# A change to a kernel

A Trainium2 kernel in raw Bass. Each change is traced through the code before it is run; then its result is given, and at the end why.

## The inputs

The reference program's inputs, by name, type and shape:

~~~text
x: float32 [64, 64, 128]
ctx_1024: float32 [64, 64, 128]
mask_1x1xSx1024_fk0: float32 [1, 1, 64, 128]
g_xattn: float32 [2]
g_ffn: float32 [2]
L0_xattn_positional_encoding: float32 [128, 128]
L0_xattn_content_bias: float32 [16, 8]
L0_xattn_position_bias: float32 [16, 8]
L0_xattn_Wq: float32 [128, 16, 8]
L0_xattn_Wkc: float32 [128, 16, 8]
L0_xattn_Wkp: float32 [128, 16, 8]
L0_xattn_Wv: float32 [128, 16, 8]
L0_xattn_Wo: float32 [16, 8, 128]
L0_ffn_W1: float32 [512, 128]
L0_ffn_b1: float32 [512]
L0_ffn_W2: float32 [128, 512]
L0_ffn_b2: float32 [128]
L0_ffn_scale: float32 []
L1_xattn_Wq: float32 [128, 128]
L1_xattn_Wk: float32 [128, 128]
L1_xattn_Wv: float32 [128, 128]
L1_xattn_Wo: float32 [128, 128]
L1_xattn_pre_g: float32 [128]
L1_xattn_pre_b: float32 [128]
L1_xattn_ln_g: float32 [128]
L1_xattn_ln_b: float32 [128]
L1_ffn_Wr: float32 [128, 8]
L1_ffn_br: float32 [8]
L1_ffn_W1: float32 [8, 128, 512]
L1_ffn_b1: float32 [8, 512]
L1_ffn_W2: float32 [8, 512, 128]
L1_ffn_b2: float32 [8, 128]
~~~

## The kernel

This version passes the check below. Parts that the changes do not touch are left out, as marked.

~~~python
from contextlib import ExitStack
import numpy as np
import concourse.bass as bass
from concourse import mybir
F32 = mybir.dt.float32
BF16 = mybir.dt.bfloat16
F32R = mybir.dt.float32r
U32 = mybir.dt.uint32
ALU = mybir.AluOpType
ACT = mybir.ActivationFunctionType
AX = mybir.AxisListType.X
P = 128
NSEQ, SEQ, D = 64, 64, 128
TILES = NSEQ * SEQ // P
GROUPS, GT = 8, 4
GN = NSEQ // GROUPS
GTOK = GT * P
NEG_INF = -1.0e9
EPS = 1e-5
H0, S0 = 16, 8
KEYS = 2 * SEQ
BLK = 16
NBLK = NSEQ // BLK
SCALE0 = 1.0 / float(np.sqrt(S0))
PARTS = 3
Q_PARTS = (0, 1, 2, 0, 1, 0)
K_PARTS = (0, 0, 0, 1, 1, 2)
WIN = SEQ - 1 + KEYS + 1
REV = KEYS + 1
H1, S1 = 8, 16
SCALE1 = 1.0 / float(np.sqrt(D))
# ... lines 32 to 35 left out
def layout(widths):
    at, out = 0, {}
    for name, w in widths:
        out[name] = (at, at + w)
        at += w
    return out, at
CONSTS, CONST_W = layout([
    ("ident", P), ("tokens_of_i", 2 * 512), ("sel_first", GT * 32), ("sel_second", 32),
    ("same_seq", GTOK), ("same_e", 4), ("same_r", P), ("same_seq_tok", 8), ("head_rows", H0), ("iota", NE), ("bias_on", 1), ("minus_upper", 1)])
PARAMS, PARAM_W = layout([
    ("cb", 1), ("pb", 1), ("b1_0", HC), ("pre_g", 1), ("pre_b", 1), ("b1_1", NE * HC),
    ("b2_0", D), ("ln_g", D), ("ln_b", D), ("br", NE), ("scale", 1), ("g_xattn", 2), ("g_ffn", 2)])
WEIGHTS0, WEIGHT0_W = layout([("wq", D), ("wkc", D), ("wkp", D), ("wv", D), ("pe", D)])
WEIGHTS1, WEIGHT1_W = layout([
    ("wo0", D), ("w1t", HID), ("w2t", HID), ("wq1", 2 * D), ("wk1", 2 * D), ("wv1", D), ("wo1", D), ("wr", NE)])
def constants():
# ... lines 52 to 55 left out
    put("ident", np.eye(P))
    i_of = np.repeat(np.arange(SEQ), BLK)[None, :]
    put("tokens_of_i", p % SEQ == i_of)
    col = np.arange(32)[None, :]
    put("sel_first", np.concatenate(
        [(2 * t + p // SEQ == col // 4) & (p % SEQ == 1 + 2 * (col % 4)) for t in range(GT)], 1))
    put("sel_second", (p // SEQ == col // 4 % 2) & (p % SEQ == 9 + 2 * (col % 4)))
    row = np.arange(32)[:, None]
    put("same_seq", row // 4 == np.arange(GTOK)[None, :] // SEQ)
    put("same_e", row % 4 == np.arange(4)[None, :])
    put("same_r", row // 8 == np.arange(P)[None, :] % 4)
    put("same_seq_tok", p // SEQ == np.arange(8)[None, :] // 4)
    put("head_rows", p // S0 == np.arange(H0)[None, :])
    put("bias_on", (p % 64 >= 48) & (p % 64 < 48 + PARTS))
    put("minus_upper", -1.0 * (p >= 64))
    put("iota", np.broadcast_to(np.arange(NE), (P, NE)))
    return c
class Count:
    def __init__(self, eng, sem):
        self.eng, self.sem, self.base, self.it, self.per, self.k = eng, sem, 0, 0, 0, 0
    def enter(self, it, per):
        self.base, self.it, self.per, self.k = self.base + self.k, it, per, 0
    def leave(self, rounds):
        assert self.k == self.per, (self.k, self.per)
        self.base, self.it, self.per, self.k = self.base + rounds * self.per, 0, 0, 0
    def step(self, ins):
        self.k += 1
# ... lines 83 to 89 stand in the diff
        def sem(name):
            return ctx.enter_context(nc.semaphore(name))
        psum = ctx.enter_context(nc.psum_tensor("psum", [P, 8, 512], F32))
        X = sb("X", [P, GROUPS, GTOK])
        C = sb("C", [P, GROUPS, GTOK])
# ... lines 95 to 101 stand in the diff
        rstd = sb("rstd", [P, GT])
        neg_half = sb("neg_half", [P, GT])
        eps_tile = sb("eps_tile", [P, GT])
        tanh_x = sb("tanh_x", [P, 2])
        tanh_f = sb("tanh_f", [P, 2])
        def cst(name, rows=P):
            return CST[0:rows, CONSTS[name][0]:CONSTS[name][1]]
        def prm(name, k=None):
# ... lines 110 to 113 left out
        ident = cst("ident")
        passed = sem("passed")
        def carry(eng):
            eng.sem_inc(passed, 1)
        def ln_stats(dve, count, src, ready):
            for t in range(GT):
                ins = dve.bn_stats(stats[:, t, :], src[:, t, :])
                if t == GT - 1:
                    count.step(ins)
            carry(dve)
            for t in range(GT):
                ins = dve.bn_aggr(moments[:, t, :], stats[:, t, :])
            ins.then_inc(ready, 1)
# ... lines 127 to 129 left out
        def ln_apply(dve, dst, src):
            for t in range(GT):
                ins = dve.tensor_scalar(dst[:, t, :], src[:, t, :], moments[:, t, 0:1], rstd[:, t:t + 1],
                                        ALU.subtract, ALU.mult)
            return ins
# ... lines 135 to 137 left out
        V_all = sb("V_all", [P, NSEQ, H0, S0 + 1], stack=heads_ctx)
        kp_stack = sb("kp_stack", [P, H0, WIN], BF16, heads_ctx)
        proj_ctx = ExitStack()
        WT0 = sb("WT0", [P, WEIGHT0_W], stack=proj_ctx)
        c_now = sb("c_now", [P, GT, D], stack=proj_ctx)
        refT = sb("refT", [P, GN, KEYS], stack=proj_ctx)
        qz = sb("qz", [P, GTOK], stack=proj_ctx)
        qr = sb("qr", [P, GTOK], stack=proj_ctx)
        kr = sb("kr", [P, 2 * GTOK], stack=proj_ctx)
        q_part = sb("q_part", [P, PARTS, GTOK], BF16, proj_ctx)
        k_part = sb("k_part", [P, PARTS, 2 * GTOK], BF16, proj_ctx)
        peT = sb("peT", [P, KEYS], stack=proj_ctx)
        kpT = sb("kpT", [P, KEYS], stack=proj_ctx)
        kp_r = sb("kp_r", [P, KEYS], stack=proj_ctx)
        kp_part = sb("kp_part", [P, PARTS, KEYS], BF16, proj_ctx)
        bias_rows = sb("bias_rows", [P, H0], stack=proj_ctx)
        bias_diff = sb("bias_diff", [P, 1], stack=proj_ctx)
        bp = sb("bp", [H0, KEYS], stack=proj_ctx)
        bp_part = sb("bp_part", [H0, PARTS, KEYS], BF16, proj_ctx)
# ... lines 157 to 199 left out
        with nc.Block() as block:
            @block.sync
            def _(sp):
# ... lines 203 to 207 left out
                for g in range(GROUPS):
# ... lines 209 to 212 left out
                sp.dma_start(kp_scratch.rearrange("a p r -> p a r"), kp_part[:, :, :]).then_inc(kp_stored, 16)
                sp.wait_ge(kp_stored, 16)
                sp.wait_ge(stack_zero, 1)
                kv = kp_scratch.rearrange("a (h s) r -> a s h r", s=S0)
                for half, at in ((0, 0), (64, REV)):
                    w = min(KEYS, WIN - at)
                    for row, part in enumerate(K_PARTS):
                        sp.dma_start(kp_stack[half + S0 * row:half + S0 * (row + 1), :, at:at + w],
                                     kv[part, :, :, 0:w]).then_inc(kp_stacked, 16)
                    for part in range(PARTS):
                        sp.dma_start(kp_stack[half + 48 + part:half + 49 + part, :, at:at + w],
                                     bp_part[:, part, 0:w]).then_inc(kp_stacked, 16)
                with sp.Fori(0, GROUPS) as g:
                    sp.wait_ge(q_third, g + 1)
                    for c, part in enumerate(Q_PARTS):
                        sp.dma_start(q_scratch[:, c, :, g, :], q_part[:, part, :]).then_inc(q_stored, 16)
                    sp.wait_ge(k_third, g + 1)
                    for c, part in enumerate(K_PARTS):
                        sp.dma_start(k_scratch[:, c, :, g, :], k_part[:, part, :]).then_inc(k_stored, 16)
                sp.wait_ge(q_stored, 16 * 6 * GROUPS)
                sp.wait_ge(k_stored, 16 * 6 * GROUPS)
# ... lines 234 to 236 left out
            def _(pool):
# ... lines 238 to 241 left out
                pool.memset(kp_stack[:, :, :], 0.0).then_inc(stack_zero, 1)
                pool.memset(V_all[:, :, :, :], 1.0).then_inc(v_kept, 1)
                pool.wait_ge(x_loaded, 32 * GROUPS)
                with pool.Fori(0, GROUPS) as g:
# ... lines 246 to 251 left out
                    pool.tensor_tensor(q_part[:, 2, :], qr[:, :], q_part[:, 1, :], ALU.subtract)\
                        .then_inc(q_third, 1)
                    pool.wait_ge(k_second, g + 1)
                    pool.tensor_tensor(k_part[:, 2, :], kr[:, :], k_part[:, 1, :], ALU.subtract)\
                        .then_inc(k_third, 1)
                    count.leave(GROUPS)
            @block.scalar
            def _(act):
# ... lines 260 to 262 left out
                with act.Fori(0, GROUPS) as g:
                    act.wait_ge(turned_p, 2 * g + 2)
                    act.wait_ge(v_done, g)
                    act.activation(refT[:, :, 0:SEQ], T_c.rearrange("p (n i) -> p n i", n=GN), ACT.Copy)\
# ... lines 267 to 269 left out
                    act.activation(q_part[:, 0, :], qz[:, :], ACT.Copy).then_inc(q_first, 1)
                    act.wait_ge(k_done, g + 1)
                    act.wait_ge(k_stored, 16 * 6 * g)
                    act.activation(k_part[:, 0, :], K_ps.rearrange("p a b -> p (a b)"), ACT.Copy)\
                        .then_inc(k_first, 1)
                    act.wait_ge(qr_ready, g + 1)
                    act.activation(q_part[:, 1, :], qr[:, :], ACT.Copy).then_inc(q_second, 1)
                    act.wait_ge(kr_ready, g + 1)
                    act.activation(k_part[:, 1, :], kr[:, :], ACT.Copy).then_inc(k_second, 1)
            @block.vector
            def _(dve):
# ... lines 281 to 284 left out
                count.step(dve.tensor_tensor(bias_diff[:, :], prm("pb"), prm("cb"), ALU.subtract))
                dve.tensor_scalar(bias_rows[:, :], cst("head_rows"), bias_diff[:, :], SCALE0,
                                  ALU.mult, ALU.mult).then_inc(bias_ready, 1)
# ... lines 288 to 290 left out
                def split(src, rest, part):
                    count.step(dve.tensor_copy(part[:, 0, :], src))
                    count.step(dve.tensor_tensor(rest, src, part[:, 0, :], ALU.subtract))
                    count.step(dve.tensor_copy(part[:, 1, :], rest))
                    return dve.tensor_tensor(part[:, 2, :], rest, part[:, 1, :], ALU.subtract)
                count.step(split(kpT[:, :], kp_r[:, :], kp_part))
                dve.wait_ge(bp_done, 1)
                count.step(dve.tensor_copy(bp[:, :], Q_ps[0:H0, 0:KEYS]))
                split(bp[:, :], kp_r[0:H0, :], bp_part).then_inc(kp_split, 1)
                dve.wait_ge(x_loaded, 32 * GROUPS)
                with dve.Fori(0, GROUPS) as g:
                    count.enter(g, 1)
# ... lines 303 to 309 left out
                    dve.tensor_copy(refT[:, :, SEQ:KEYS], T_x.rearrange("p (n i) -> p n i", n=GN))\
# ... lines 311 to 313 left out
                    dve.tensor_scalar(qz[:, :], Q_ps, prm("cb"), SCALE0, ALU.add, ALU.mult)\
# ... lines 315 to 317 left out
                    dve.tensor_tensor(qr[:, :], qz[:, :], q_part[:, 0, :], ALU.subtract).then_inc(qr_ready, 1)
                    dve.wait_ge(k_first, g + 1)
                    dve.wait_ge(k_third, g)
                    dve.tensor_tensor(kr[:, :], K_ps.rearrange("p a b -> p (a b)"), k_part[:, 0, :],
                                      ALU.subtract).then_inc(kr_ready, 1)
                    dve.wait_ge(v_done, g + 1)
                    dve.wait_ge(v_kept, 1)
                    dve.tensor_copy(
                        V_all[:, :, :, :].rearrange("p (g n) h s -> p g n h s", n=GN)[:, g, :, :, 0:S0]
                        .rearrange("p n h s -> p (n h) s"),
                        V_ps.rearrange("p a (n h s) -> p (a n h) s", h=H0, s=S0)).then_inc(v_kept, 1)
                    count.leave(GROUPS)
            @block.tensor
            def _(pe):
                pe.wait_ge(loaded, 48)
                pe.transpose(T_x[:, 0:P], wt0("pe"), ident).then_inc(pe_turned, 1)
# ... lines 334 to 337 left out
                pe.matmul(Q_ps[0:H0, 0:KEYS], bias_rows[:, :], kpT[:, :], start=True, stop=True)\
                  .then_inc(bp_done, 1)
                pe.wait_ge(kp_split, 1)
                with pe.Fori(0, GROUPS) as g:
                    pe.wait_ge(xn_p, g + 1)
                    pe.wait_ge(refx_ready, g)
                    for t in range(GT):
                        mm = pe.transpose(T_x[:, t * P:(t + 1) * P], xn[:, t, :], ident)
# ... lines 346 to 348 left out
                    for t in range(GT):
                        mm = pe.transpose(T_c[:, t * P:(t + 1) * P], c_now[:, t, :], ident)
# ... lines 351 to 353 left out
                    pe.matmul(Q_ps, wt0("wq"), refT[:, :, SEQ:KEYS], start=True, stop=True).then_inc(q_done, 1)
# ... lines 355 to 365 left out
        proj_ctx.close()
        att_ctx = ExitStack()
        UTOK = BLK * SEQ
        UNITS = H0 * NBLK
        ROUND = 3 * NBLK
        ROUNDS = UNITS // ROUND
        q_stack = [sb(f"q_stack{b}", [P, UTOK], BF16, att_ctx) for b in range(3)]
# ... lines 373 to 389 stand in the diff
        unit_loaded = [sem(f"unit_loaded{b}") for b in range(3)]
        window_ready = sem("window_ready")
        scored = sem("scored")
        quads_ready = sem("quads_ready")
        quads_turned = sem("quads_turned")
        max_ready = sem("max_ready")
        row_ready = [sem(f"row_ready{b}") for b in range(2)]
        shifted = sem("shifted")
# ... lines 398 to 407 stand in the diff
            return not isinstance(it, int) or 0 <= ROUND * it + k < UNITS
        def head_of(it, k):
            return (ROUND // NBLK) * it + k // NBLK
        def wait_units(eng, sem, it, k, per=1, of=1):
            done = per * ((ROUND // of) * it + (k - 1) // of + 1)
            if not isinstance(done, int) or done > 0:
                eng.wait_ge(sem, done)
        def run_steps(eng, step, rounds=ROUNDS, count=None, per=0):
            for k in range(-3, 1):
                step(0, k)
            with eng.Fori(0, rounds) as it:
                if count:
                    count.enter(it, per)
                for k in range(1, ROUND + 1):
                    step(it, k)
                if count:
                    count.leave(rounds)
            for k in range(1, UNITS - ROUND * rounds):
                step(rounds, k)
        with nc.Block() as block:
            @block.sync
            def _(sp):
# ... lines 430 to 432 left out
                def load_unit(it, k):
                    h, blk, b = head_of(it, k), k % NBLK, k % 3
                    for half, shift in ((0, 0), (64, 1)):
                        sp.dma_start(q_stack[b][half:half + 48, 0:UTOK - shift],
                                     qv[h, :, blk * UTOK + shift:(blk + 1) * UTOK]).then_inc(unit_loaded[b], 16)
                    sp.dma_start(k_stack[b][0:48, :], kv[h, :, blk * 2 * UTOK:(blk + 1) * 2 * UTOK])\
                      .then_inc(unit_loaded[b], 16)
                for n in range(3):
                    load_unit(0, n)
                def step(it, k):
                    if is_unit(it, k + 2):
                        b = k % 2
# ... lines 445 to 471 stand in the diff
                    if is_unit(it, k + 1):
                        wait_units(act, shifted, it, k + 2)
                        wait_units(act, values_done, it, k)
# ... lines 475 to 487 stand in the diff
                count.step(dve.tensor_copy(mask_high[:, :], neg_mask[:, :]))
                dve.scalar_tensor_tensor(out=mask2[:, :], in0=mask_high[:, :].bitcast(F32), scalar=cst("minus_upper"),
                                         in1=neg_mask[:, :], op0=ALU.mult, op1=ALU.add).then_inc(mask_ready, 1)
                def step(it, k):
                    if is_unit(it, k + 3):
                        wait_units(dve, scored, it, k + 4)
                        dve.tensor_reduce(max_quads[(k + 3) % 2][:, :],
                                          S_ps[(k + 3) % 3].rearrange("p a (b c) -> p (a b) c", c=32), AX, ALU.max,
                                          apply_transpose=True).then_inc(quads_ready, 1)
                    if is_unit(it, k + 2):
                        b = k % 2
# ... lines 499 to 522 stand in the diff
                pe.wait_ge(stack_set, 6)
                def scores(it, k):
                    b, wnd = k % 3, window[k // NBLK % 3]
                    sv = S_ps[b].rearrange("p a (i n) -> p a i n", n=BLK)
                    qn = q_stack[b][0:64, :].rearrange("p (n a i) -> p n a i", n=BLK, a=2)
                    qi = q_stack[b][:, :].rearrange("p (n i) -> p i n", n=BLK)
                    wait_units(pe, exp_done, it, k - 2)
                    for a in range(2):
# ... lines 531 to 533 left out
                    for n in range(BLK):
                        for a in range(2):
                            pe.matmul(sv[:, a, :, n], k_stack[b][:, n * KEYS:(n + 1) * KEYS], qn[:, n, a, :],
                                      start=False, stop=False, skip_group_check=True)
                    if k % NBLK == 0:
                        pe.wait_ge(window_ready, head_of(it, k) + 1)
                    for i in range(SEQ):
                        mm = pe.matmul(sv[:, i // 32, i % 32, :], wnd[:, SEQ - 1 - i:SEQ - 1 - i + KEYS], qi[:, i, :],
                                       start=False, stop=False, skip_group_check=True)
                    mm.then_inc(scored, 1)
                def step(it, k):
# ... lines 545 to 551 stand in the diff
                                           start=False, stop=True, skip_group_check=True)
                        mm.then_inc(shifted, 1)
                    if is_unit(it, k + 2):
                        wait_units(pe, quads_ready, it, k + 3)
# ... lines 556 to 567 stand in the diff
        heads_ctx.close()
        W1E = sb("W1E", [P, NE, HID])
        W2E = sb("W2E", [P, NE, HC, D])
# ... lines 571 to 577 stand in the diff
        odd1 = sb("odd1", [P, GN, 4], stack=ffn_ctx)
        odd2 = sb("odd2", [P, GN, 4], stack=ffn_ctx)
        up = sb("up", [32, GTOK], stack=ffn_ctx)
        even1 = sb("even1", [32, 4, P], stack=ffn_ctx)
        masked2 = sb("masked2", [32, GT * P], stack=ffn_ctx)
        picked2 = sb("picked2", [32, GT, 32], stack=ffn_ctx)
        even2 = sb("even2", [32, GT, 4, 32], stack=ffn_ctx)
        hT = sb("hT", [P, HC, GTOK], stack=ffn_ctx)
# ... lines 586 to 592 stand in the diff
        scale_col = prm("scale")
# ... lines 594 to 599 stand in the diff
                sp.wait_ge(experts_loaded, 48)
# ... lines 601 to 619 stand in the diff
                        act.wait_ge(F["h_done"], HC * g + e + 1)
                        act.activation(hT[:, e, :], psum[:, 5 + e % 2, :], ACT.Gelu, bias=prm("b1_0", e))\
                           .then_inc(F["h_ready"], 1)
                    act.wait_ge(F["low_turned"], g + 1)
                    act.activation(lowT[:, :], psum[0:32, 4, :], ACT.Copy).then_inc(F["lowT_ready"], 1)
            @block.vector
# ... lines 626 to 633 stand in the diff
                       .then_inc(F["x1_ready"], 1)
                    dve.wait_ge(F["x1_ready"], g + 1)
                    ln_stats(dve, count, x1, F["stats_f"])
                    dve.wait_ge(F["rstd_f"], g + 1)
                    dve.wait_ge(F["stats_f"], g + 1)
                    ln_apply(dve, xn, x1).then_inc(F["xn_f"], 1)
                    dve.wait_ge(F["xT_ready"], g + 1)
                    xv = xT[:, :].rearrange("p (n i) -> p n i", n=GN)
                    dve.tensor_copy(odd1[:, :, :], xv[:, :, 2:10:2])
                    dve.tensor_copy(odd2[:, :, :], xv[:, :, 10:18:2]).then_inc(F["odd_ready"], 1)
                    dve.wait_ge(F["even_picked"], g + 1)
                    dve.tensor_tensor(
                        even1[:, :, :], psum[0:32, 2, 0:P].rearrange("p (o a) -> p o a", o=1).broadcast_to([32, 4, P]),
                        same_e.rearrange("p (e o) -> p e o", o=1).broadcast_to([32, 4, P]), ALU.mult)\
                       .then_inc(F["even1_ready"], 1)
                    count.step(dve.tensor_tensor(
                        tiles(masked2[:, :]), tiles(psum[0:32, 3, :]),
                        cst("same_r", 32).rearrange("p (o a) -> p o a", o=1).broadcast_to([32, GT, P]), ALU.mult))
                    count.step(dve.tensor_reduce(picked2[:, :, :].rearrange("p t a -> p (t a)"),
                                                 masked2[:, :].rearrange("p (c r) -> p c r", r=4), AX, ALU.add))
                    dve.tensor_tensor(
                        even2[:, :, :, :],
                        picked2[:, :, :].rearrange("p t (o a) -> p t o a", o=1).broadcast_to([32, GT, 4, 32]),
                        same_e.rearrange("p (u e o) -> p u e o", o=1, u=1).broadcast_to([32, GT, 4, 32]), ALU.mult)\
                       .then_inc(F["even2_ready"], 1)
                    dve.wait_ge(F["up_done"], g + 1)
                    dve.scalar_tensor_tensor(out=up[:, :], in0=psum[0:32, 4, :], scalar=scale_col[0:32, :],
                                             in1=cst("same_seq", 32), op0=ALU.mult, op1=ALU.mult)\
                       .then_inc(F["up_ready"], 1)
                    dve.wait_ge(F["low_done"], g + 1)
                    dve.scalar_tensor_tensor(
                        out=low[:, :, :], in0=psum[:, 1, 0:P].rearrange("p (c e) -> p c e", e=8), scalar=scale_col,
                        in1=cst("same_seq_tok").rearrange("p (o e) -> p o e", o=1).broadcast_to([P, GT * HC, 8]),
                        op0=ALU.mult, op1=ALU.mult).then_inc(F["low_ready"], 1)
                    dve.wait_ge(F["ffn_done"], g + 1)
                    count.step(dve.tensor_tensor(
                        fin[:, :, :], tiles(psum[:, 7, :]),
                        prm("b2_0").rearrange("p (o d) -> p o d", o=1).broadcast_to([P, GT, D]), ALU.add))
                    count.step(dve.scalar_tensor_tensor(
                        out=tiles(X[:, g, :]), in0=fin[:, :, :], scalar=tanh_f[:, 0:1], in1=x1[:, :, :],
                        op0=ALU.mult, op1=ALU.add))
                    count.leave(GROUPS)
# ... lines 676 to 686 stand in the diff
                        mm = pe.matmul(psum[:, 1, t * P:(t + 1) * P], oT[:, t * P:(t + 1) * P], wt1("wo0"),
                                       start=True, stop=True)
                    mm.then_inc(F["y_done"], 1)
                    pe.wait_ge(F["xn_f"], g + 1)
                    for t in range(GT):
                        mm = pe.transpose(psum[:, 0, t * P:(t + 1) * P], xn[:, t, :], ident)
                    mm.then_inc(F["x_turned"], 1)
# ... lines 694 to 700 left out
                    mm.then_inc(F["even_picked"], 1)
# ... lines 702 to 727 left out
                    for t in range(GT):
                        mm = pe.transpose(psum[0:32, 4, t * P:(t + 1) * P],
                                          low[:, HC * t:HC * t + HC, :].rearrange("p c e -> p (c e)"), ident)
# ... lines 731 to 738 left out
        ffn_ctx.close()
        a1_ctx = ExitStack()
        x2 = sb("x2", [P, GT, D], stack=a1_ctx)
        c2 = sb("c2", [P, GT, D], stack=a1_ctx)
        xm = sb("xm", [P, GT, D], stack=a1_ctx)
        cn = sb("cn", [P, GT, D], stack=a1_ctx)
        qnT = sb("qnT", [P, GTOK], stack=a1_ctx)
        knT = sb("knT", [P, GTOK], stack=a1_ctx)
        cT = sb("cT", [P, GTOK], stack=a1_ctx)
        q1 = sb("q1", [P, 2, GTOK], stack=a1_ctx)
        k1 = sb("k1", [P, 2, GTOK], stack=a1_ctx)
        v1 = sb("v1", [P, GT, 2, D], stack=a1_ctx)
        s1 = [sb(f"s1_{b}", [P, 4, 2, SEQ], stack=a1_ctx) for b in range(2)]
        e1 = [sb(f"e1_{b}", [P, 4, 2, SEQ], stack=a1_ctx) for b in range(2)]
# ... lines 753 to 756 left out
        o1 = sb("o1", [P, GT, D], stack=a1_ctx)
        on = sb("on", [P, GT, D], stack=a1_ctx)
        onT = sb("onT", [P, GTOK], stack=a1_ctx)
        gl = sb("gl", [P, GT, D], stack=a1_ctx)
# ... lines 761 to 764 left out
        with nc.Block() as block:
            @block.gpsimd
            def _(pool):
                count = Count(pool, A["pool_1"])
                with pool.Fori(0, GROUPS) as g:
                    count.enter(g, 4)
# ... lines 771 to 775 left out
                    count.leave(GROUPS)
            @block.scalar
            def _(act):
                with act.Fori(0, GROUPS) as g:
# ... lines 780 to 783 left out
                    act.activation(cT[:, :], psum[:, 2, :], ACT.Copy).then_inc(A["cT_ready"], 1)
# ... lines 785 to 787 left out
                    for a in range(2):
                        act.wait_ge(A["q_done1"], 2 * g + a + 1)
                        act.activation(q1[:, a, :], psum[:, 3, :], ACT.Copy, scale=SCALE1).then_inc(A["q_ready1"], 1)
                        act.wait_ge(A["k_done1"], 2 * g + a + 1)
                        act.activation(k1[:, a, :], psum[:, 4, :], ACT.Copy).then_inc(A["k_ready1"], 1)
                    act.wait_ge(A["v_done1"], g + 1)
                    act.activation(v1[:, :, :, :].rearrange("p t m d -> p (t m d)"),
                                   psum[:, 5:7, :].rearrange("p a b -> p (a b)"), ACT.Copy)\
                       .then_inc(A["v_ready1"], 1)
                    for t in range(GT + 1):
# ... lines 798 to 802 left out
                        if t >= 1:
                            act.wait_ge(A["e_turned"], GT * g + t)
                            act.wait_ge(A["o_done1"], GT * g + max(t - 2, 0))
                            act.activation(eT[(t - 1) % 2][:, :, :].rearrange("p c q -> p (c q)"),
                                           psum[:, 3 + (t - 1) % 2, :], ACT.Copy).then_inc(A["eT_ready"], 1)
                    act.wait_ge(A["on_turned"], g + 1)
                    act.activation(onT[:, :], psum[:, 0, :], ACT.Copy).then_inc(A["onT_ready"], 1)
# ... lines 810 to 813 left out
            def _(dve):
# ... lines 815 to 820 left out
                with dve.Fori(0, GROUPS) as g:
# ... lines 822 to 826 left out
                    for t in range(GT + 1):
                        if t < GT:
# ... lines 829 to 831 left out
                            for half in range(2):
                                banks = psum[:, (1, 5)[half]:(1, 5)[half] + 2, t * P:(t + 1) * P]
                                ins = dve.tensor_scalar(
# ... lines 835 to 849 left out
                    for u in range(GT):
                        for a in range(2):
                            ins = dve.tensor_tensor(
# ... lines 853 to 855 left out
                    ins.then_inc(A["o_ready1"], 1)
# ... lines 857 to 870 left out
            def _(pe):
# ... lines 872 to 875 left out
                with pe.Fori(0, GROUPS) as g:
# ... lines 877 to 893 left out
                    for t in range(GT):
                        bank, at = 5 + t // 2, (t % 2) * 2 * D
# ... lines 896 to 905 left out
                    for t in range(GT):
                        for h in range(H1):
                            r = slice(32 * (h % 4), 32 * (h % 4) + S1)
                            for m in range(2):
                                c = slice(t * P + SEQ * m, t * P + SEQ * (m + 1))
                                mm = pe.matmul(psum[64 * m:64 * m + 64, (1, 2, 5, 6)[h % 4],
                                                    t * P + SEQ * (h // 4):t * P + SEQ * (h // 4 + 1)],
                                               q1[r, h // 4, c], k1[r, h // 4, c], start=True, stop=True,
                                               tile_position=(32 * (h % 4), 64 * m))
# ... lines 915 to 964 left out
        ov = out.rearrange("(g t m) s d -> (m s) g t d", t=GT, m=2)
        NB = NE * HC
        with nc.Block() as block:
            @block.sync
            def _(sp):
                with sp.Fori(0, GROUPS // 2) as gg:
                    for b in range(2):
                        sp.wait_ge(M["res_ready"], 2 * gg + b + 1)
                        sp.dma_start(ov[:, 2 * gg + b, :, :], res[b][:, :, :]).then_inc(stored[b], 16)
                for b in range(2):
                    sp.wait_ge(stored[b], 16 * (GROUPS // 2))
# ... lines 976 to 984 left out
            def _(act):
                with act.Fori(0, GROUPS // 2) as gg:
                    for b in range(2):
                        g = 2 * gg + b
                        act.wait_ge(M["turned_e"], g + 1)
                        act.activation(x3T[b][:, :], psum[:, 0, :], ACT.Copy).then_inc(M["xT_e"], 1)
# ... lines 991 to 993 left out
                        act.activation(gT[:, :], psum[0:NE, 1, :], ACT.Copy).then_inc(M["gT_ready"], 1)
# ... lines 995 to 1001 left out
            def _(dve):
                count = Count(dve, M["dve_e"])
                with dve.Fori(0, GROUPS // 2) as gg:
                    count.enter(gg, 2 * (9 + 2 * GT - 1))
                    for b in range(2):
# ... lines 1007 to 1016 left out
                        for t in range(GT):
                            ins = dve.max(best[:, t, :], logits[:, t, :])
                        count.step(ins)
                        carry(dve)
                        for t in range(GT):
                            ins = dve.max_index(place[:, t, :], best[:, t, :], logits[:, t, :])
                        count.step(ins)
                        count.step(dve.tensor_copy(placef[:, :, :], place[:, :, :]))
                        dve.tensor_tensor(both[:, :], best[:, :, 1], best[:, :, 0], ALU.subtract)\
# ... lines 1026 to 1028 left out
                        count.step(dve.reciprocal(weight[:, 0, :], weight[:, 1, :]))
                        count.step(dve.tensor_tensor(weight[:, 1, :], second[:, :], weight[:, 0, :], ALU.mult))
                        for t in range(GT):
                            for n in range(2):
                                ins = dve.tensor_scalar(pick[:, n, :], cst("iota"), placef[:, t, n:n + 1],
                                                        weight[:, n, t:t + 1], ALU.is_equal, ALU.mult)
                            count.step(ins)
                            ins = dve.tensor_tensor(gates[b][:, t, :], pick[:, 0, :], pick[:, 1, :], ALU.add)
                            if t < GT - 1:
                                count.step(ins)
                        ins.then_inc(M["gates_done"], 1)
# ... lines 1040 to 1042 left out
                        for e in range(NE + 1):
# ... lines 1044 to 1050 left out
                            if e >= 1:
# ... lines 1052 to 1054 left out
                                for t in range(GT):
                                    ins = dve.scalar_tensor_tensor(
                                        out=acc[b][:, t, :], in0=psum[:, 6 + u % 2, t * P:(t + 1) * P],
                                        scalar=gates[b][:, t, u:u + 1], in1=acc[b][:, t, :],
                                        op0=ALU.mult, op1=ALU.add)
                                ins.then_inc(M["added"], 1)
                        dve.wait_ge(M["added"], NE * g + NE)
                        dve.wait_ge(stored[b], 16 * gg)
                        dve.scalar_tensor_tensor(out=res[b][:, :, :], in0=acc[b][:, :, :], scalar=tanh_f[:, 1:2],
                                                 in1=tiles(X[:, g, :]), op0=ALU.mult, op1=ALU.add)\
                           .then_inc(M["res_ready"], 1)
                    count.leave(GROUPS // 2)
            @block.tensor
            def _(pe):
                pe.wait_ge(experts_loaded, 48)
                with pe.Fori(0, GROUPS // 2) as gg:
                    for b in range(2):
                        g = 2 * gg + b
                        pe.wait_ge(M["xn_e"], g + 1)
                        for t in range(GT):
                            mm = pe.transpose(psum[:, 0, t * P:(t + 1) * P], x3[b][:, t, :], ident)
# ... lines 1076 to 1082 left out
                        for t in range(GT):
                            mm = pe.transpose(psum[0:NE, 1, t * P:(t + 1) * P], gates[b][:, t, :], ident)
# ... lines 1085 to 1110 left out
def kernel(**inputs):
# ... lines 1112 to 1120 left out
    def spread(m):
        a = np.zeros((D, H1, 32), m.dtype)
        a[:, :, :S1] = m.reshape(D, H1, S1)
# ... lines 1124 to 1131 left out
    weights1 = packed([
        w["L0_xattn_Wo"], w["L0_ffn_W1"].T, w["L0_ffn_W2"].T.reshape(HC, P, D).transpose(1, 0, 2),
        spread(w["L1_xattn_Wq"]), spread(w["L1_xattn_Wk"]), w["L1_xattn_Wv"], w["L1_xattn_Wo"], w["L1_ffn_Wr"]],
        WEIGHT1_W)
    arrays = {
        "x": w["x"], "ctx": w["ctx_1024"], "mask": w["mask_1x1xSx1024_fk0"].reshape(SEQ, KEYS),
        "consts": constants(), "params": params, "weights0": weights0, "weights1": weights1,
        "w1e": w["L1_ffn_W1"].transpose(1, 0, 2), "w2e": w["L1_ffn_W2"].reshape(NE, HC, P, D).transpose(2, 0, 1, 3),
        "b2e": w["L1_ffn_b2"]}
    arrays = {k: np.ascontiguousarray(a) for k, a in arrays.items()}
    nc = bacc.Bacc("TRN2", target_bir_lowering=False, num_devices=1)
    ins = [nc.dram_tensor(k, a.shape, mybir.dt.from_np(a.dtype), kind="ExternalInput").ap()
# ... lines 1144 to 1150 stand in the diff
    return r.results[0]["out"]
~~~

## The check

Each version is built for the chip and then run in the instruction-level simulator with its race detector on. The run must end, and the outputs must be finite and agree with the reference within bounds. A version can fail by a data race, a semaphore race, a deadlock, NaN or inf, wrong values, a read of memory that it has not written, or a refusal by the build. The simulator fills memory that was never written with NaN and refuses most reads of bytes that still belong to an earlier tile. The race detector takes semaphore waits and drains, with what follows from them, as order. Queue order serves between TensorE's matmuls and transposes, except in the row-tile case below; on another engine it does not order a compute instruction's write after an earlier compute instruction's read, whatever the distance. It also counts as data races, when nothing orders them, two engines on one PSUM bank and 32-partition quadrant, reads included; two matmuls from different row tiles of one tiling mode into one bank and quadrant; and two Pool instructions in which different Q7 cores both read or both write the same 16 partitions, the cores being counted from each operand's start partition. A wait on an engine's compute instruction covers its earlier compute instructions. Most reads of SBUF or PSUM bytes last written under another tensor's name are refused, padding included.

## Change 1, to the kernel above

~~~diff
--- before.py
+++ after.py
@@ -83,7 +83,7 @@
         ins.then_inc(self.sem, 1)
         self.eng.wait_ge(self.sem, self.base + self.it * self.per + self.k)
 def flamingo_kernel(nc, x, ctx_in, mask, consts, params, weights0, weights1, w1e, w2e, b2e,
-                    q_scratch, k_scratch, kp_scratch, out):
+                    q_scratch, k_scratch, kp_scratch, ot_scratch, st_scratch, out):
     with ExitStack() as ctx:
         def sb(name, shape, dt=F32, stack=ctx):
             return stack.enter_context(nc.sbuf_tensor(name, shape, dt))
@@ -95,7 +95,8 @@
         CST = sb("CST", [P, CONST_W])
         PRM = sb("PRM", [P, PARAM_W])
         WT1 = sb("WT1", [P, WEIGHT1_W])
-        O_all = sb("O_all", [P, TILES, H0, S0])
+        O_all = sb("O_all", [P, GROUPS, GTOK])
+        sums = sb("sums", [P, GROUPS, GTOK])
         xn = sb("xn", [P, GT, D])
         stats = sb("stats", [P, GT, 6])
         moments = sb("moments", [P, GT, 2])
@@ -373,17 +374,19 @@
         k_stack = [sb(f"k_stack{b}", [64, BLK * KEYS], BF16, att_ctx) for b in range(3)]
         window = [sb(f"window{b}", [P, WIN], BF16, att_ctx) for b in range(3)]
         probs = [sb(f"probs{b}", [P, UTOK], stack=att_ctx) for b in range(2)]
-        max_row = [sb(f"max_row{b}", [2, UTOK], F32R, att_ctx) for b in range(2)]
+        max_row = [sb(f"max_row{b}", [PARTS, UTOK], BF16, att_ctx) for b in range(2)]
         max_quads = [sb(f"max_quads{b}", [P, 32], stack=att_ctx) for b in range(2)]
         neg_max = [sb(f"neg_max{b}", [32, 32], stack=att_ctx) for b in range(2)]
-        neg_max2 = [sb(f"neg_max2_{b}", [32, 2, 32], F32R, att_ctx) for b in range(2)]
-        ones_rows = sb("ones_rows", [2, P], F32R, att_ctx)
+        max_rest = sb("max_rest", [32, 32], stack=att_ctx)
+        max_part = [sb(f"max_part{b}", [32, PARTS, 32], BF16, att_ctx) for b in range(2)]
+        ones_rows = sb("ones_rows", [PARTS, P], BF16, att_ctx)
+        v_now = [sb(f"v_now{b}", [P, BLK, S0 + 1], stack=att_ctx) for b in range(2)]
+        o_sum = [sb(f"o_sum{b}", [P, UTOK], stack=att_ctx) for b in range(2)]
         mask_sb = sb("mask_sb", [P, KEYS], stack=att_ctx)
         neg_mask = sb("neg_mask", [P, KEYS], stack=att_ctx)
         mask_high = sb("mask_high", [P, KEYS], F32R, att_ctx)
         mask2 = sb("mask2", [P, KEYS], F32R, att_ctx)
         tokens2 = sb("tokens2", [P, UTOK], F32R, att_ctx)
-        inv_sum = [sb(f"inv_sum{b}", [P, 8], stack=att_ctx) for b in range(2)]
         stack_set = sem("stack_set")
         mask_loaded = sem("mask_loaded")
         mask_ready = sem("mask_ready")
@@ -398,10 +401,13 @@
         exp_done = sem("exp_done")
         values_done = sem("values_done")
         dve_a = sem("dve_a")
-        normed = sem("normed")
+        v_staged = sem("v_staged")
+        o_copied = sem("o_copied")
+        o_moved = [sem(f"o_moved{b}") for b in range(2)]
         S_ps = [psum[:, 2 * b:2 * b + 2, :] for b in range(3)]
-        R_ps, O_ps = psum[0:32, 6, 0:P], psum[:, 7, 0:8 * 2 * (S0 + 1)]
-        o_view = O_ps.rearrange("p (t c) -> p t c", t=8)
+        R_ps = psum[0:32, 6, 0:P]
+        o_rows = [slice(32 * (b + 1), 32 * (b + 1) + S0 + 1) for b in range(2)]
+        O_ps = [psum[o_rows[b], 6:8, :] for b in range(2)]
         qv = q_scratch.rearrange("h c s g t -> h (c s) (g t)")
         kv = k_scratch.rearrange("h c s g t -> h (c s) (g t)")
         def is_unit(it, k):
@@ -445,27 +451,38 @@
                         wait_units(sp, max_ready, it, k + 3)
                         carry(sp)
                         wait_units(sp, shifted, it, k + 1)
-                        for part in range(2):
-                            sp.dma_start(max_row[b][part:part + 1, :].rearrange("o (b c) -> o b c", c=32).bitcast(F32),
-                                         neg_max2[b][:, part, :].bitcast(F32)).then_inc(row_ready[b], 16)
+                        for part in range(PARTS):
+                            sp.dma_start(max_row[b][part:part + 1, :].rearrange("o (b c) -> o b c", c=32),
+                                         max_part[b][:, part, :]).then_inc(row_ready[b], 16)
+                    if is_unit(it, k):
+                        b, h, blk = k % 2, head_of(it, k), k % NBLK
+                        wait_units(sp, o_copied, it, k + 1)
+                        carry(sp)
+                        at, rows = blk * UTOK, o_rows[b]
+                        sp.dma_start(ot_scratch[h, :, at:at + UTOK], o_sum[b][rows.start:rows.start + S0, :])                          .then_inc(o_moved[b], 16)
+                        sp.dma_start(st_scratch[h, :, at:at + UTOK], o_sum[b][rows.stop - 1:rows.stop, :])                          .then_inc(o_moved[b], 16)
                     if is_unit(it, k + 6):
                         wait_units(sp, scored, it, k + 4)
                         carry(sp)
                         load_unit(it, k + 6)
                 run_steps(sp, step, ROUNDS - 1)
+                for b in range(2):
+                    sp.wait_ge(o_moved[b], 32 * UNITS // 2)
             @block.gpsimd
             def _(pool):
                 for b in range(3):
                     pool.memset(k_stack[b][:, :], 0.0).then_inc(stack_set, 1)
-                def copy_window(it, j):
-                    wait_units(pool, scored, it, NBLK * (j - 2))
-                    pool.tensor_copy(window[j % 3][:, :], kp_stack[:, 3 * it + j, :]).then_inc(window_ready, 1)
-                for j in range(3):
-                    copy_window(0, j)
-                with pool.Fori(0, ROUNDS - 1) as it:
-                    for j in range(3, 6):
-                        copy_window(it, j)
-                copy_window(ROUNDS - 1, 3)
+                vv = V_all[:, :, :, :].rearrange("p (b n) h s -> p b n h s", b=NBLK)
+                def step(it, k):
+                    if is_unit(it, k + 3) and (k + 3) % NBLK == 0:
+                        wait_units(pool, scored, it, k + 2)
+                        carry(pool)
+                        pool.tensor_copy(window[(k + 3) // NBLK % 3][:, :], kp_stack[:, head_of(it, k + 3), :])                            .then_inc(window_ready, 1)
+                    if is_unit(it, k + 3):
+                        wait_units(pool, values_done, it, k + 2)
+                        carry(pool)
+                        pool.tensor_copy(v_now[(k + 3) % 2][:, :, :], vv[:, (k + 3) % NBLK, :, head_of(it, k + 3), :])                            .then_inc(v_staged, 1)
+                run_steps(pool, step)
             @block.scalar
             def _(act):
                 def step(it, k):
@@ -475,13 +492,18 @@
                         act.activation(probs[(k + 1) % 2][:, :].rearrange("p (n i) -> p i n", n=BLK),
                                        S_ps[(k + 1) % 3].rearrange("p a (i n) -> p (a i) n", n=BLK), ACT.Exp)\
                            .then_inc(exp_done, 1)
+                    if is_unit(it, k):
+                        b = k % 2
+                        wait_units(act, values_done, it, k + 1)
+                        wait_units(act, o_moved[b], it, k - 1, 32, 2)
+                        act.activation(o_sum[b][o_rows[b], :].rearrange("p (a c) -> p a c", a=2), O_ps[b], ACT.Copy)                           .then_inc(o_copied, 1)
                 run_steps(act, step)
             @block.vector
             def _(dve):
                 count = Count(dve, dve_a)
                 for b in range(3):
                     dve.tensor_copy(q_stack[b][:, :], cst("bias_on").broadcast_to([P, UTOK])).then_inc(stack_set, 1)
-                dve.memset(ones_rows[:, :].bitcast(F32), 1.0).then_inc(mask_ready, 1)
+                dve.memset(ones_rows[:, :], 1.0).then_inc(mask_ready, 1)
                 dve.tensor_copy(tokens2[:, :], cst("tokens_of_i")).then_inc(mask_ready, 1)
                 dve.wait_ge(mask_loaded, 32)
                 count.step(dve.tensor_scalar(neg_mask[:, :], mask_sb[:, :], NEG_INF, None, ALU.mult))
@@ -499,24 +521,13 @@
                         wait_units(dve, quads_turned, it, k + 3)
                         count.step(dve.tensor_reduce(neg_max[b][:, :], R_ps.rearrange("p (q c) -> p c q", q=4), AX,
                                                      ALU.max, negate=True))
-                        wait_units(dve, row_ready[b], it, k + 1, 32, 2)
-                        count.step(dve.tensor_copy(neg_max2[b][:, 0, :], neg_max[b][:, :]))
-                        dve.tensor_tensor(neg_max2[b][:, 1, :], neg_max[b][:, :], neg_max2[b][:, 0, :].bitcast(F32),
-                                          ALU.subtract).then_inc(max_ready, 1)
-                    if is_unit(it, k):
-                        b, h, t0 = k % 2, head_of(it, k), (k % NBLK) * 8
-                        wait_units(dve, values_done, it, k + 1)
-                        wait_units(dve, normed, it, k)
-                        dve.reciprocal(inv_sum[b][0:64, :], o_view[0:64, :, S0])
-                        count.step(dve.reciprocal(inv_sum[b][64:128, :], o_view[64:128, :, 2 * S0 + 1]))
-                        for m in range(2):
-                            r = slice(64 * m, 64 * m + 64)
-                            ins = dve.tensor_tensor(
-                                O_all[r, t0:t0 + 8, h, :], o_view[r, :, m * (S0 + 1):m * (S0 + 1) + S0],
-                                inv_sum[b][r, :].rearrange("p (t o) -> p t o", o=1).broadcast_to([64, 8, S0]),
-                                ALU.mult)
-                        ins.then_inc(normed, 1)
-                run_steps(dve, step, count=count, per=3 * ROUND)
+                        wait_units(dve, row_ready[b], it, k + 1, 48, 2)
+                        part = max_part[b]
+                        count.step(dve.tensor_copy(part[:, 0, :], neg_max[b][:, :]))
+                        count.step(dve.tensor_tensor(max_rest[:, :], neg_max[b][:, :], part[:, 0, :], ALU.subtract))
+                        count.step(dve.tensor_copy(part[:, 1, :], max_rest[:, :]))
+                        dve.tensor_tensor(part[:, 2, :], max_rest[:, :], part[:, 1, :], ALU.subtract)                           .then_inc(max_ready, 1)
+                run_steps(dve, step, count=count, per=4 * ROUND)
             @block.tensor
             def _(pe):
                 pe.wait_ge(mask_ready, 3)
@@ -545,7 +556,7 @@
                     if is_unit(it, k + 3):
                         scores(it, k + 3)
                     if is_unit(it, k + 1):
-                        wait_units(pe, row_ready[(k + 1) % 2], it, k + 2, 32, 2)
+                        wait_units(pe, row_ready[(k + 1) % 2], it, k + 2, 48, 2)
                         for a in range(2):
                             mm = pe.matmul(S_ps[(k + 1) % 3][:, a, :], ones_rows[:, :],
                                            max_row[(k + 1) % 2][:, 512 * a:512 * a + 512],
@@ -556,12 +567,14 @@
                         wait_units(pe, max_ready, it, k + 2)
                         pe.transpose(R_ps, max_quads[k % 2][:, :], ident).then_inc(quads_turned, 1)
                     if is_unit(it, k):
-                        h, n0 = head_of(it, k), (k % NBLK) * BLK
+                        b = k % 2
+                        wait_units(pe, v_staged, it, k + 1)
                         wait_units(pe, exp_done, it, k + 1)
-                        wait_units(pe, normed, it, k)
-                        for t in range(8):
-                            mm = pe.matmul(o_view[:, t, :], probs[k % 2][:, t * P:(t + 1) * P],
-                                           V_all[:, n0 + 2 * t:n0 + 2 * t + 2, h, :], start=True, stop=True)
+                        wait_units(pe, o_copied, it, k - 1)
+                        for n in range(BLK):
+                            mm = pe.matmul(O_ps[b][:, n // 8, n % 8 * SEQ:(n % 8 + 1) * SEQ], v_now[b][:, n, :],
+                                           probs[b][:, n * SEQ:(n + 1) * SEQ], start=True, stop=True,
+                                           tile_position=(0, 32 * (b + 1)))
                         mm.then_inc(values_done, 1)
                 run_steps(pe, step)
         att_ctx.close()
@@ -571,7 +584,6 @@
         B2E = sb("B2E", [NE, D])
         experts_loaded = sem("experts_loaded")
         ffn_ctx = ExitStack()
-        o_now = sb("o_now", [P, GT, D], stack=ffn_ctx)
         oT = sb("oT", [P, GTOK], stack=ffn_ctx)
         x1 = sb("x1", [P, GT, D], stack=ffn_ctx)
         xT = sb("xT", [P, GTOK], stack=ffn_ctx)
@@ -586,7 +598,7 @@
         low = sb("low", [P, GT * HC, 8], stack=ffn_ctx)
         lowT = sb("lowT", [32, GTOK], stack=ffn_ctx)
         fin = sb("fin", [P, GT, D], stack=ffn_ctx)
-        names = ("o_staged o_turned oT_ready y_done x1_ready stats_f rstd_f xn_f x_turned xT_ready even_picked "
+        names = ("o_loaded oT_ready y_done x1_ready stats_f rstd_f xn_f x_turned xT_ready even_picked "
                  "odd_ready up_done up_ready even1_ready even2_ready h_done h_ready low_done low_ready "
                  "low_turned lowT_ready ffn_done dve_f pool_f x_ffn").split()
         F = {name: sem(name) for name in names}
@@ -594,6 +606,11 @@
         with nc.Block() as block:
             @block.sync
             def _(sp):
+                for h in range(H0):
+                    sp.dma_start(sums[S0 * h:S0 * h + S0, :, :].rearrange("p g t -> p (g t)"),
+                                 st_scratch[h, :, :].broadcast_to([S0, NSEQ * SEQ])).then_inc(F["o_loaded"], 16)
+                sp.dma_start(O_all[:, :, :].rearrange("p g t -> p (g t)"),
+                             ot_scratch.rearrange("h s t -> (h s) t")).then_inc(F["o_loaded"], 16)
                 sp.dma_start(W1E[:, :, :], w1e).then_inc(experts_loaded, 16)
                 sp.dma_start(W2E[:, :, :, :], w2e).then_inc(experts_loaded, 16)
                 sp.dma_start(B2E[:, :], b2e).then_inc(experts_loaded, 16)
@@ -601,19 +618,14 @@
             @block.gpsimd
             def _(pool):
                 count = Count(pool, F["pool_f"])
-                ov = O_all[:, :, :, :].rearrange("p (g t) h s -> p g t (h s)", g=GROUPS)
                 with pool.Fori(0, GROUPS) as g:
                     count.enter(g, 1)
-                    pool.wait_ge(F["o_turned"], g)
-                    pool.tensor_copy(o_now[:, :, :], ov[:, g, :, :]).then_inc(F["o_staged"], 1)
                     pool.wait_ge(F["stats_f"], g + 1)
                     ln_rstd(pool, count, F["rstd_f"])
                     count.leave(GROUPS)
             @block.scalar
             def _(act):
                 with act.Fori(0, GROUPS) as g:
-                    act.wait_ge(F["o_turned"], g + 1)
-                    act.activation(oT[:, :], psum[:, 0, :], ACT.Copy).then_inc(F["oT_ready"], 1)
                     act.wait_ge(F["x_turned"], g + 1)
                     act.activation(xT[:, :], psum[:, 0, :], ACT.Copy).then_inc(F["xT_ready"], 1)
                     for e in range(HC):
@@ -626,8 +638,12 @@
             def _(dve):
                 count = Count(dve, F["dve_f"])
                 same_e = cst("same_e", 32)
+                dve.wait_ge(F["o_loaded"], 16 * (H0 + 1))
                 with dve.Fori(0, GROUPS) as g:
-                    count.enter(g, 5)
+                    count.enter(g, 6)
+                    count.step(dve.reciprocal(sums[:, g, :], sums[:, g, :]))
+                    dve.wait_ge(F["y_done"], g)
+                    dve.tensor_tensor(oT[:, :], O_all[:, g, :], sums[:, g, :], ALU.mult).then_inc(F["oT_ready"], 1)
                     dve.wait_ge(F["y_done"], g + 1)
                     dve.scalar_tensor_tensor(out=x1[:, :, :], in0=tiles(psum[:, 1, :]), scalar=tanh_x[:, 0:1],
                                              in1=tiles(X[:, g, :]), op0=ALU.mult, op1=ALU.add)\
@@ -676,11 +692,6 @@
             @block.tensor
             def _(pe):
                 with pe.Fori(0, GROUPS) as g:
-                    pe.wait_ge(F["o_staged"], g + 1)
-                    pe.wait_ge(F["xT_ready"], g)
-                    for t in range(GT):
-                        mm = pe.transpose(psum[:, 0, t * P:(t + 1) * P], o_now[:, t, :], ident)
-                    mm.then_inc(F["o_turned"], 1)
                     pe.wait_ge(F["oT_ready"], g + 1)
                     pe.wait_ge(F["low_ready"], g)
                     for t in range(GT):
@@ -1144,7 +1155,9 @@
            for k, a in arrays.items()]
     scratch = [nc.dram_tensor("q_scratch", [H0, len(Q_PARTS), S0, GROUPS, GTOK], BF16, kind="Internal").ap(),
                nc.dram_tensor("k_scratch", [H0, len(K_PARTS), S0, GROUPS, 2 * GTOK], BF16, kind="Internal").ap(),
-               nc.dram_tensor("kp_scratch", [PARTS, P, KEYS], BF16, kind="Internal").ap()]
+               nc.dram_tensor("kp_scratch", [PARTS, P, KEYS], BF16, kind="Internal").ap(),
+               nc.dram_tensor("ot_scratch", [H0, S0, NSEQ * SEQ], F32, kind="Internal").ap(),
+               nc.dram_tensor("st_scratch", [H0, 1, NSEQ * SEQ], F32, kind="Internal").ap()]
     out = nc.dram_tensor("out", [NSEQ, SEQ, D], F32, kind="ExternalOutput").ap()
     flamingo_kernel(nc, *ins, *scratch, out)
     r = run_bass_kernel_spmd(nc, [arrays], core_ids=[0])
~~~

### Trace

1. Hunks in order.
- Signature: adds `ot_scratch` and `st_scratch`.
- `O_all` becomes [P, GROUPS, GTOK] (same bytes); `sums` adds 16 KiB.
- Attention tiles: `max_row`, `max_part` and `ones_rows` are BF16 with three parts; `max_rest`, `v_now` (2) and `o_sum` (2) are new; `inv_sum` and `neg_max2` go.
- Semaphores `v_staged`, `o_copied`, `o_moved[2]` replace `normed`. `R_ps` is bank 6, rows 0:32. `O_ps[b]` is banks 6:8, rows 32:49 or 64:81.
- SP: three row DMAs per unit, two output DMAs, a final wait.
- Pool: one `step` now copies windows and stages `v_now`.
- ACT: copies `O_ps[b]` into `o_sum[b]`.
- DVE: three-way split, count per 4*ROUND; the normalising is removed.
- PE: row waits of 48; the value matmul has V stationary, in column tile 32 or 64.
- FFN: SP loads `sums` and `O_all`; DVE makes `oT`; the `o_now` staging and transposes are removed.
- Host: two new Internal tensors.

2. Space. The common tiles come to X, C, O_all, sums 65536; CST 1990*4 = 7960; WT1 1928*4 = 7712 and PRM 437*4 = 1748 (taking NE = 8, HC = 4, HID = 512, set in lines left out); xn and the small tiles 2240. That is 85196. `V_all` 69632 and `kp_stack` 6144 give 160972. Attention: q_stack 6144, k_stack 12288, window 1152, probs 8192, max_row 4096, quads/neg_max/rest/part/ones 1280, v_now 2176, o_sum 8192, masks 2048, tokens2 4096, in all 49664. The total is 210636 against about 208 KiB = 212992, the usable figure the Trainium skill's SBUF page gives. It fits by some 2.3 KB, barring tiles in unseen lines.

3. PSUM. `S_ps` holds banks 0-5. Bank 6 is shared by `R_ps` (quadrant 0), `O_ps[0]` (quadrant 1) and `O_ps[1]` (quadrant 2). Can DVE reading `R_ps` collide with PE writing `O_ps`, or ACT reading it? The Trainium skill's PSUM page says that different quadrants of one bank may be accessed together, and these ranges never share a quadrant. The matmul has K=128 and M=17 from partition 32 or 64, and `tile_position=(0, 32 * (b + 1))` agrees with the output's start. Each of the 16 matmuls is its own group, so clearing bits in the quadrant loses no sum.

4. DVE counts. Each `is_unit(it, k + 2)` step has four `count.step` calls: reduce, part 0, rest, part 1. Twelve steps make 48 = `4 * ROUND`. `max_rest` is a single buffer, and its last reader is the uncounted part 2 subtract. Could the next unit overwrite it early? The next unit's counted reduce is a later DVE instruction, and the wait on it covers the subtract before `max_rest` is written. `row_ready` for unit k+2 is 48*(6*it + k//2 + 1), which is the number of earlier units of that parity times three DMAs. That closes.

5. Output path. For unit k, ACT waits `o_moved[b]` at 32*(6*it + (k-2)//2 + 1): 0 for units 0 and 1, 32 for units 2 and 3, 64 for unit 4. Each unit adds two DMAs of 16 on its own parity, and the next same-parity DMAs need `o_copied`, which itself follows this wait, so the increments do not mix. PE waits `o_copied` >= k-1, so units up to k-2 are copied before `O_ps[b]` is rewritten. Nothing is open here.

6. Pool `step`, new order. Per step it does, in program order: the window copy if (k+3)%4 == 0; then `wait_units(pool, values_done, it, k + 2)` and the `v_now` copy for unit k+3. With `of=1`, the wait value is 12*it + k + 2.
- k=-3: window 0 with no wait (value -1); `v_now` unit 0. `window_ready` = 1, `v_staged` = 1.
- k=-2: value 0, no wait; unit 1 staged.
- k=-1: waits `values_done` >= 1; then stages unit 2.
- k=0: waits `values_done` >= 2; then stages unit 3.
- k=1 (first loop trip): unit 4 starts head 1, so window 1 is copied here, raising `window_ready` to 2.
The buffer choice `v_now[(k + 3) % 2]` makes the wait real: unit 3 reuses the buffer unit 1 reads.

7. PE `step`, printed order: `scores(it, k + 3)`, then the shift for k+1, then the transpose for k+2, then the values of unit k. In `scores`: `if k % NBLK == 0: pe.wait_ge(window_ready, head_of(it, k) + 1)`.
- k=-3: scores 0 needs `window_ready` >= 1, which is met.
- k=-2, -1, 0: scores 1, 2, 3, all in head 0, with no window wait.
- k=0, last part: values of unit 0 (`v_staged` >= 1, `exp_done` >= 1). `values_done` = 1.
- k=1: scores 4 needs `window_ready` >= 2. The values of unit 1 come later in this same step.

8. Can Pool supply that window? Pool reaches its step 1 only after its step 0, which waits `values_done` >= 2. The second increment is the values of unit 1, in PE step 1 behind `scores(0, 4)`. PE sits on `window_ready` >= 2 while Pool sits on `values_done` >= 2. Each waits for an instruction queued behind the other's wait.

9. Is there another way out? `window_ready` is incremented only by Pool's window copy, and `values_done` only by PE's last value matmul of a unit. Both streams are in program order; the skill's only reordering is LDWEIGHTS pulled ahead of matmuls, never a matmul past a blocked semaphore wait. The removed code copied windows 0, 1 and 2 before its loop, waiting only on `scored` of two heads back, so it had no such tie. `exp_done` >= 2 for scores 4 is met, since the shift of unit 1 is issued in PE step 0. Only the window wait blocks, and it does so on every schedule.

10. Other engines then drain: ACT can copy unit 0 and SP can move it, but neither raises the two semaphores. For the FFN hunk, briefly: `sums` and `O_all` are fully loaded before `dve.wait_ge(F["o_loaded"], 16 * (H0 + 1))`; `oT` is rewritten only after `y_done` >= g; six counted steps (reciprocal added to five) agree with `count.enter(g, 6)`. The stage is never reached.

11. Weighing. No certain build refusal or race appeared; the space margin is small but positive. The Pool and PE cycle at unit 4 is certain and comes before any output. The forecast is a deadlock in the attention block.

Verdict before the run: it deadlocks (chance of passing: 3 in 100).

### Result

The version deadlocked.

~~~text
DeadlockException: Deadlock detected!
simulate(): machine quiescent with 41 timeline(s) still parked — deadlock:
  core 0 I-1139: parked on SemWait { wait: SyncWait { sync_type: semaphore, id: 155, ant_name: Some("values_done"), wait_mode: sem_ge_imm, wait_value: Some(2), wait_reg: None }, receive_overhead_ns: 8 }
  core 0 I-1336: parked on SemWait { wait: SyncWait { sync_type: semaphore, id: 153, ant_name: Some("shifted"), wait_mode: sem_ge_reg, wait_value: None, wait_reg: Some("Activation_tmp_1332") }, receive_overhead_ns: 4 }
  core 0 I-1539: parked on SemWait { wait: SyncWait { sync_type: semaphore, id: 147, ant_name: Some("scored"), wait_mode: sem_ge_reg, wait_value: None, wait_reg: Some("DVE_tmp_1536") }, receive_overhead_ns: 7 }
  core 0 I-2349: parked on SemWait { wait: SyncWait { sync_type: semaphore, id: 146, ant_name: Some("window_ready"), wait_mode: sem_ge_reg, wait_value: None, wait_reg: Some("PE_tmp_2346") }, receive_overhead_ns: 29 }
[cut]
~~~

## Trying a fix

Step 8 found this fault: `I-1139` is Pool's `values_done` >= 2 in its step 0, and `I-2349`, on `window_ready`, is PE in `scores(0, 4)`. The repair can free window 1 from that wait; staging `v_now` one step later does so and keeps both buffers.

~~~diff
--- before.py
+++ after.py
@@ -479,8 +479,8 @@
                         carry(pool)
                         pool.tensor_copy(window[(k + 3) // NBLK % 3][:, :], kp_stack[:, head_of(it, k + 3), :])                            .then_inc(window_ready, 1)
-                    if is_unit(it, k + 3):
-                        wait_units(pool, values_done, it, k + 2)
+                    if is_unit(it, k + 2):
+                        wait_units(pool, values_done, it, k + 1)
                         carry(pool)
-                        pool.tensor_copy(v_now[(k + 3) % 2][:, :, :], vv[:, (k + 3) % NBLK, :, head_of(it, k + 3), :])                            .then_inc(v_staged, 1)
+                        pool.tensor_copy(v_now[k % 2][:, :, :], vv[:, (k + 2) % NBLK, :, head_of(it, k + 2), :])                            .then_inc(v_staged, 1)
                 run_steps(pool, step)
             @block.scalar
~~~

Before the window for unit k+3, Pool now needs only `values_done` >= k, which PE reaches in step k-1. Unit k+2 still waits for unit k, the last reader of its buffer, and unit 63 is staged in the tail. The main risk is a second fault that the deadlock hid: a semaphore race, the column-tile matmul, or a DMA shape in the FFN loads. The counts traced for these close. Chance of passing: 82 in 100.

The patched version passed the check.

The run confirms the cure: the cycle is gone and later stages run. It does not test the patched version on a chip. The forecast's "needs only `values_done` >= k" omits the `scored` >= k+2 wait, which PE meets in step k-2. No semaphore wait is added: unit k+2 still waits for unit k. Staging comes one step later, so in every fourth step the window copy for unit k+3 now stands ahead of the staging of unit k+2 in Pool's queue. Another mend (not run): copy each window one step earlier, with window 0 ahead of the steps and Pool's loop one round shorter. In the full loop `is_unit` lets every step pass, and the last one would copy a window for a head 16 that does not exist.

## Why change 1 failed

The deciding rule comes from the code: two in-order streams with crossed semaphore waits, each waiting for an increment queued behind the other's wait. The earlier kernel copied three windows before its Pool loop and waited only on `scored`, at a count that PE reaches without the window about to be copied, so its window copies had no such tie. A chip would hang on the same waits (not run).

The trace in hindsight. The forecast was right, and steps 6 to 9 decided it.

Step 1, "rows 32:49 or 64:81": `S0 + 1` is 9, so 32:41 and 64:73. Step 3, "M=17": it is 9; the quadrants stay the same.

Step 2, "`V_all` 69632": 64*16*9*4 = 36864. "v_now 2176": 2*16*9*4 = 1152. "160972" becomes 128204, "49664" becomes 48640, "210636" becomes 176844, and "some 2.3 KB" becomes about 35 KiB. Step 11, "the space margin is small", falls with it.

Step 9, "`scored` of two heads back": window j waited for `scored` >= 12*it + 4*j - 8, which covers the head three back, the last user of that buffer. For windows 0, 1 and 2 that value is 0 or less, so they were copied with no wait.

Step 2 took NE, HC and HID from left-out lines. The build of the patched version was accepted, which settles the space doubt.

To carry over. When a copy with its own wait joins an in-order stream that also feeds another engine, check for each prefetch distance whether the wait's increment is queued, on that engine, behind something this stream supplies later.
